# A change to a kernel

A Trainium2 kernel in raw Bass. Each change is traced through the code before it is run; then its result is given, and at the end why.

## The inputs

From the reference program:

~~~python
kernel_name = 'mk_sandwich_d1_jaxref_r4_bc5a52'
~~~

The reference program's inputs, by name, type and shape:

~~~text
L0_attn_x: float32 [8, 512, 512]
L0_attn_Wq: float32 [512, 512]
L0_attn_bq: float32 [512]
L0_attn_Wk: float32 [128, 512]
L0_attn_bk: float32 [128]
L0_attn_Wv: float32 [128, 512]
L0_attn_bv: float32 [128]
L0_attn_Wo: float32 [512, 512]
L0_attn_bo: float32 [512]
L0_ffn_wa: float32 [512, 16]
L0_ffn_rg: float32 [16, 512, 256]
L0_ffn_rgb: float32 [16, 256]
L0_ffn_rw1: float32 [16, 512, 256]
L0_ffn_rb1: float32 [16, 256]
L0_ffn_rw2: float32 [16, 256, 512]
L0_ffn_rb2: float32 [16, 512]
L0_ffn_sg: float32 [2, 512, 256]
L0_ffn_sgb: float32 [2, 256]
L0_ffn_sw1: float32 [2, 512, 256]
L0_ffn_sb1: float32 [2, 256]
L0_ffn_sw2: float32 [2, 256, 512]
L0_ffn_sb2: float32 [2, 512]
~~~

## The kernel

This version passes the check below. Parts that the changes do not touch are left out, as marked.

~~~python
import numpy as np
import concourse.bass as bass
from concourse import mybir
from contextlib import ExitStack
from itertools import islice, zip_longest
F32 = mybir.dt.float32
F32R = mybir.dt.float32r
BF16 = mybir.dt.bfloat16
I32 = mybir.dt.int32
ALU = mybir.AluOpType
ACT = mybir.ActivationFunctionType
AX = mybir.AxisListType
B, T, D = 8, 512, 512
NQ, NKV, HD, GROUP = 16, 4, 32, 4
E, F, SH = 16, 256, 2
NT = B * T // 128
# ... lines 17 to 26 left out
    def wait_ge(self, sem, value):
        if value > self.seen.get(id(sem), 0):
            self.seen[id(sem)] = value
            self.e.wait_ge(sem, value)
class Tally:
    def __init__(self, sem):
        self.sem, self.n = sem, 0
    def up(self, by=1):
# ... lines 35 to 48 left out
class Banks:
    def __init__(self, first, n):
        self.first, self.n, self.at = first, n, -1
        self.busy, self.had = [False] * n, [None] * n
    def take(self, step):
        self.at += 1
        while self.busy[self.at % self.n]:
            assert not all(self.busy)
            self.at += 1
        i = self.at % self.n
        before, self.had[i], self.busy[i] = self.had[i], step, True
        return self.first + i, before
    def done(self, bank):
        self.busy[bank - self.first] = False
class Plan:
    def __init__(self):
        self.steps, self.nth, self.counts = [], {}, {}
        self.bank, self.before, self.slot, self.slot_before = {}, {}, {}, {}
    def add(self, *step):
        self.steps.append(step)
        n = self.counts[step[0]] = self.counts.get(step[0], 0) + 1
        self.nth[step] = n
        return step
    def on(self, banks, step, name=None):
        self.bank[step], self.before[step] = banks.take(name or step)
        return self.bank[step]
# ... lines 75 to 84 left out
def plan_attention():
    P = Plan()
# ... lines 87 to 166 left out
    def maxima(b, p):
        def turn(g):
# ... lines 169 to 298 left out
        for x_ in range(SH):
# ... lines 300 to 305 left out
    def zeros(b):
        for n in range(NS * b // (B - 1), NS * (b + 1) // (B - 1)):
            P.add("zero", n)
            yield
# ... lines 310 to 339 left out
        interleave((heads(b, 1), 1), *side)
    interleave((tail(B - 1), 1), (weights, 1))
# ... lines 342 to 390 stand in the diff
            TR.done(P.on(TR, s))
        if 0 <= j < NS:
            s = P.add("rup", j)
            GU.done(P.on(GU, s))
        if 0 <= j - 1 < NS:
            s = P.add("rturn", j - 1)
            TR.done(P.on(TR, s))
        if 0 <= j - 2 < NS:
# ... lines 399 to 405 stand in the diff
    XS = nc.dram_tensor("xs_scratch", [NS * 128, XW], F32, kind="Internal").ap()
    Z = nc.dram_tensor("z_scratch", [NT * 128 + 128, D], F32, kind="Internal").ap()
# ... lines 408 to 410 left out
    PA, PM = plan_attention(), plan_moe()
    ctx = ExitStack()
    with ctx:
        def sem(name):
            return ctx.enter_context(nc.semaphore(name))
        def sems(name, n):
            return [sem(f"{name}{i}") for i in range(n)]
        bank = [ctx.enter_context(nc.psum_tensor(f"bank{i}", [128, 512], F32)) for i in range(8)]
# ... lines 419 to 421 left out
        ident = ctx.enter_context(nc.sbuf_tensor("ident", [128, 128], F32))
        ones = ctx.enter_context(nc.sbuf_tensor("ones", [2, 128], F32R))
        mhalf = ctx.enter_context(nc.sbuf_tensor("mhalf", [128, 4], F32))
        def here():
            return -(-nc.sbuf_base // 32) * 32
# ... lines 427 to 453 left out
        with actx:
            def sb(name, shape, dt=F32):
                return actx.enter_context(nc.sbuf_tensor(name, shape, dt))
# ... lines 457 to 472 left out
            Pt = sb("P", [128, NP, 512])
# ... lines 474 to 507 left out
            at = low + 5 * 12288
# ... lines 509 to 512 left out
            wst = nc.alloc_sbuf_tensor_at("wst", [128, 3072], F32, offset=low)
            ws = nc.alloc_sbuf_tensor_at("ws", [128, SH, 2, 3072], F32R, offset=low + 12288)
            assert low + 12288 + SH * 24576 <= mid
        fctx = ExitStack()
        with fctx:
            def sb2(name, shape, dt=F32):
                return fctx.enter_context(nc.sbuf_tensor(name, shape, dt))
            assert here() == low
            sb2("taken", [128, 5 * 3072])
# ... lines 522 to 539 stand in the diff
            ohj = sb2("ohj", [48, 2, 128], F32R)
            pidx = sb2("pidx", [48, 1])
            wd = sb2("wd", [128, 2, NT, 2])
            own = sb2("own", [128, 80])
            wcol = sb2("wcol", [128, 8])
            pcol = sb2("pcol", [128, 4])
# ... lines 546 to 553 left out
        NG = NT // 4
# ... lines 555 to 562 left out
        out_g = out.rearrange("b t d -> (b t) d").rearrange("(g p i) d -> g p (i d)", g=NG, p=128)
        def group(v, g, lo=0, hi=4):
            return v[:, 4 * g + lo:4 * g + hi, :].rearrange("p t d -> p (t d)")
        comb_dve, wd_pool, m_dve, up_pool = sem("comb_dve"), sem("wd_pool"), sem("m_dve"), sem("up_pool")
        rank_pe, cnt_pe, rank_dve, route_dve = sem("rank_pe"), sem("cnt_pe"), sem("rank_dve"), sem("route_dve")
        io_pool = sem("io_pool")
# ... lines 569 to 575 stand in the diff
        take_pe, xg_act, idx_dve, ohj_dve = sem("take_pe"), sem("xg_act"), sem("idx_dve"), sem("ohj_dve")
        rup_pe, rgl_act, rh_dve = sem("rup_pe"), sem("rgl_act"), sem("rh_dve")
        rturn_pe, hr_act, rdown_pe, yo_dve = sem("rturn_pe"), sem("hr_act"), sem("rdown_pe"), sem("yo_dve")
        d_zg, d_o = sems("d_zg", 4), sem("d_o")
        f_sum, f_psum, f_mean, f_rs, f_x1, f_out = sem("f_sum"), sem("f_psum"), sem("f_mean"), sem("f_rs"), sem("f_x1"), sem("f_out")
        read_by = {"xT": (xT_lo, "xTlo"), "max": (max_dve, "max"), "maxT": (mT_act, "mTcp"), "rb": (yn_dve, "ynm"),
                   "wo": (x1_dve, "x1"), "xnT": (xt_lo, "xtlo"), "rt": (lg_act, "lg"), "lgT": (af_act, "af"), "s": (s_exp, "s")}
        def bank_free(w, step):
            was = PA.before[step]
            if was is None:
                return
            if was[0] == "v":
                w.wait_ge(v_act, was[1] + 1)
            elif was[0] == "k":
                w.wait_ge(rope_in, 5 * was[1] + 1)
            elif was[0] == "qh":
                w.wait_ge(rope_in, 5 * was[1] + 2 + 2 * was[2] + was[3])
# ... lines 593 to 599 stand in the diff
            if was is None:
# ... lines 601 to 608 stand in the diff
            if b == B - 1 and i % 2:
                return 1, i // 2, xrb, x1b, xnb, xt2b, bst5, mv5, nb5, rs5
# ... lines 611 to 628 left out
        def attention_over(w):
# ... lines 630 to 633 left out
            w.wait_ge(w_dve, 6 * SH)
            w.wait_ge(d_zf, 16 * (NS - 1))
            for R, n in ((0, NT - 2), (1, 2)):
# ... lines 637 to 642 stand in the diff
                    "wk": (2, lambda h: wk_s[:, h, :, :].rearrange("p a b -> p (a b)")),
                    "wq": (3, lambda h: wq_s[:, h, :, :].rearrange("p a b -> p (a b)")),
                    "wo": (4, lambda h: wo_s[:, h, :, :].rearrange("p a b -> p (a b)")),
                    "wa": (5, lambda h: wa_s[:, h, :, :].rearrange("p a b -> p (a b)"))}
# ... lines 647 to 663 left out
        def _(e):
# ... lines 665 to 670 left out
            e.dma_start(bv_a, bv).then_inc(ld[6], 16)
            for name, src in (("wo", wo), ("wa", wa)):
                e.dma_start(staged[name], src).then_inc(ld[wload_of[name][0]], 16)
            e.dma_start(bo_a, bo).then_inc(ld[7], 16)
            e.dma_start(xn0[:, :], sel).then_inc(ld[8], 16)
# ... lines 676 to 684 left out
            for step in PA.steps:
# ... lines 686 to 733 left out
                elif kind == "xtlo":
# ... lines 735 to 737 left out
                    e.dma_start(XT[4 * b + i], xt2[:, :, :].bitcast(F32).rearrange("p a b -> p (a b)")).then_inc(d_s3[R], 16)
# ... lines 739 to 748 left out
                elif kind == "wload":
                    x_, = a
                    if x_ == 0:
                        first_region_free(w)
                    else:
                        w.wait_ge(w_dve, 6 * x_)
# ... lines 755 to 780 stand in the diff
            load(1)
            load_rows(0)
            load_rows(1)
            def fetch_rows(j):
# ... lines 785 to 791 stand in the diff
                    else:
                        w.wait_ge(take_pe, j - 3)
                        w.wait_ge(idx_dve, j - 3)
                    e.dma_start(xr3[:, s, :], XS[128 * j:128 * j + 128, :]).then_inc(d_xr2[s], 16)
            def fetch_w(j):
                if j < NS:
                    w.wait_ge(route_dve, 9)
# ... lines 799 to 805 stand in the diff
                    e.dma_start(ring[:, bass.ds(sl, 1), 0:2048], w1[bass.ds(ex + SH, 1)], cond=fl).then_inc(d_wr[j % 8], 16)
                    e.dma_start(ring[:, bass.ds(sl, 1), 2048:3072], w2[bass.ds(ex + SH, 1)], cond=fl).then_inc(d_wr[j % 8], 16)
# ... lines 808 to 822 stand in the diff
                        for j in range(NSLOT):
                            if j < 4:
                                fetch_rows(j)
                            fetch_w(j)
# ... lines 827 to 832 stand in the diff
            w.wait_ge(rdown_pe, NS)
# ... lines 834 to 851 left out
            e.wait_ge(d_o, 16 * 2 * NG)
        @block.scalar
        def _(e):
            w = Once(e)
            def split_hi(name):
                n, dst = wload_of[name]
                w.wait_ge(ld[n], 16)
                e.activation(dst(0), staged[name], ACT.Copy).then_inc(act_ld, 1)
            def bias(dst, a_, q, n, load, before, minus):
                row = rc[0:2, 0, 0:n]
                w.wait_ge(load, 16)
                if before:
                    w.wait_ge(act_ld, before)
                e.activation(row, a_, ACT.Copy).then_inc(act_ld, 1)
# ... lines 866 to 872 left out
            for step in PA.steps:
# ... lines 874 to 969 left out
                elif kind == "xn":
                    R, n, xr, x1, xn, xt2, bs_, mv_, nb_, rs_ = resources(*a)
                    w.wait_ge(rs2_, nth("xn", a))
                    if tile_before(*a):
                        was = tile_before(*a)
                        w.wait_ge(xnT_pe, nth("xnT", was))
                        w.wait_ge(d_s2[resources(*was)[0]], 16 * n)
                    elif R:
                        first_region_free(w)
                    else:
                        w.wait_ge(act_ld, SPLITS["sel"][0])
                    e.activation(xn[:, :], x1[:, :], ACT.Identity, scale=rs_[:, 0:1], bias=nb_[:, 0:1]).then_inc(xn_act, 1)
                elif kind == "xthi":
# ... lines 983 to 989 left out
                    e.activation(xt2[:, 0, :], bank[PA.bank[("xnT", *a)]][:, :], ACT.Copy).then_inc(xt_hi, 1)
                elif kind == "lg":
# ... lines 992 to 995 left out
                    e.activation(lg[:, n % 2, :], bank[PA.bank[("rt", *a)]][0:E, 0:128], ACT.Copy).then_inc(lg_act, 1)
                elif kind == "af":
# ... lines 998 to 1001 left out
                    e.activation(af[:, i, :], bank[PA.bank["lgT", b, i]][:, 0:E], ACT.Exp, scale=-1.0).then_inc(af_act, 1)
                elif kind == "wsplit":
                    x_, j = a
                    c_ = slice(512 * j, 512 * (j + 1))
                    if x_ == 0 and j == 0:
                        first_region_free(w)
# ... lines 1008 to 1065 stand in the diff
                e.activation(x1s[:, t, :], x1s[:, t, :], ACT.Identity, bias=nb3[:, t:t + 1]).then_inc(f_x1, 1)
        @block.vector
        def _(e):
            w = Once(e)
            chain = Tally(dve_own)
            def split_lo(name, hi):
                dst = wload_of[name][1]
                w.wait_ge(act_ld, hi)
                e.tensor_tensor(dst(1), staged[name], dst(0), ALU.subtract).then_inc(dve_ld, 1)
# ... lines 1075 to 1078 left out
            e.tensor_tensor(bv_q, bv_a, rc[0:2, 0, 0:128], ALU.subtract).then_inc(dve_ld, 1)
            e.memset(ones[:, :].bitcast(F32), 1.0).then_inc(dve_const, 1)
# ... lines 1081 to 1090 left out
            def rope_second(pb, rb_, bb, tab_, n):
                for j in range(2):
                    w.wait_ge(dve_own, chain.n)
                    e.scalar_tensor_tensor(tmp[0:n, :], pb[rb_, :], bb, tab_[rb_, 1 - j, :], ALU.add, ALU.mult).then_inc(
# ... lines 1095 to 1108 left out
            for step in PA.steps:
# ... lines 1110 to 1190 left out
                    e.tensor_tensor(y, y, bank[PA.bank["rb", b, qh, p]][:, :].rearrange("p (h q) -> p h q", h=2), ALU.mult).then_inc(yn_dve, 1)
# ... lines 1192 to 1205 left out
                elif kind == "x1":
# ... lines 1207 to 1210 left out
                    if tile_before(*a):
                        was = tile_before(*a)
# ... lines 1213 to 1227 left out
                elif kind == "ch":
# ... lines 1229 to 1235 left out
                    if n < 2:
# ... lines 1237 to 1242 left out
                        e.tensor_tensor(kk[:, :, :], kk[:, :, :], iw[:, :, :], ALU.mult).then_inc(dve_own, chain.up())
# ... lines 1244 to 1249 left out
                        if n == 0:
                            i.then_inc(dve_own, chain.up())
                            e.scalar_tensor_tensor(
                                af[:, :, :].rearrange("p a b -> p (a b)"), kk[:, :, :].rearrange("p a b -> p (a b)"), -4.0,
                                af[:, :, :].rearrange("p a b -> p (a b)"), ALU.mult, ALU.add).then_inc(ch_dve, 1)
# ... lines 1255 to 1258 left out
                    else:
# ... lines 1260 to 1263 left out
                        for n in range(2):
                            e.tensor_tensor(pp[:, n, :, :], pp[:, n, :, :], rr[:, :, :], ALU.mult).then_inc(dve_own, chain.up())
# ... lines 1266 to 1268 left out
                elif kind == "wsplit":
                    x_, j = a
                    c_ = slice(512 * j, 512 * (j + 1))
                    w.wait_ge(w_act, 6 * x_ + j + 1)
                    e.tensor_tensor(ws[:, x_, 1, c_], wst[:, c_], ws[:, x_, 0, c_], ALU.subtract).then_inc(w_dve, 1)
            attention_over(w)
            def done():
                w.wait_ge(dve_own, chain.n)
# ... lines 1277 to 1282 stand in the diff
            ca, cb, rk = fl[:, 0:512], fl[:, 512:1024], fl[:, 1024:1536]
            cmp_, io, sm = fl[:, 1536:2816], wr[:, 1, 0:1280], wr[:, 1, 1280:2048]
            v3 = lambda a_: a_.rearrange("p (t e) -> p t e", e=E)
# ... lines 1286 to 1296 stand in the diff
            te, ta, tc, be = sm[:, 0:16], sm[:, 16:32], sm[:, 32:48], sm[:, 48:64]
            ej = sm[:, 128:208]
            fg, ga, gb = sm[0:1, 208:288], sm[0:1, 288:368], sm[0:1, 368:448]
            flip = [ca, cb]
            def scan(n, st_, size, src, dst):
                done()
                e.tensor_tensor(dst[:, n:size], src[:, n:size], src[:, 0:size - n], ALU.add).then_inc(dve_own, chain.up())
                e.tensor_copy(dst[:, 0:n], src[:, 0:n]).then_inc(dve_own, chain.up())
            def route(j):
                if j == 1:
                    w.wait_ge(rank_pe, 1)
                    e.tensor_copy(rk, bank[PM.bank["route", 0]][:, :]).then_inc(rank_dve, 1)
                    w.wait_ge(cnt_pe, 1)
                    e.tensor_copy(ca, bank[PM.bank["count"]][:, :]).then_inc(rank_dve, 1)
                    w.wait_ge(rank_dve, 2)
                    e.tensor_tensor(rk, rk, ca, ALU.subtract).then_inc(dve_own, chain.up())
# ... lines 1313 to 1316 left out
                elif j == 7:
# ... lines 1318 to 1322 left out
                    e.tensor_tensor(c3, ne.rearrange("p (e o) -> p e o", o=1).to_broadcast([128, E, 32]),
                                    io[:, 0:512].rearrange("p (e j) -> p e j", e=E), ALU.is_gt).then_inc(dve_own, chain.up())
# ... lines 1325 to 1374 left out
                elif j == 11:
                    src, dst = flip
                    done()
                    e.tensor_scalar(dst, src, float(NSLOT * 2 + 1), -float(NSLOT), ALU.is_ge, ALU.mult).then_inc(dve_own, chain.up())
# ... lines 1379 to 1381 left out
                    e.tensor_scalar(dst, src, float(NSLOT + 1), -float(NSLOT), ALU.is_ge, ALU.mult).then_inc(dve_own, chain.up())
# ... lines 1383 to 1390 left out
            for step in PM.steps:
                kind, n = step
# ... lines 1393 to 1412 stand in the diff
                        e.tensor_copy(xs[:, s, k, 512:514], wd[:, k, t, :]).then_inc(row_dve, 1)
                elif kind == "take":
# ... lines 1415 to 1421 left out
                    e.tensor_scalar(pcol[:, s:s + 1], xr3[:, s, 513:514], 0.0, own[:, n:n + 1],
                                    ALU.is_equal, ALU.mult).then_inc(dve_own, chain.up())
# ... lines 1424 to 1430 left out
                elif kind == "rup":
                    q = n % 2
# ... lines 1433 to 1439 stand in the diff
                    if n >= 3:
                        w.wait_ge(d_ys[o], 16 * (n // 3))
                    e.tensor_scalar(yo[:, o, :], bank[PM.bank[step]][:, :], wcol[:, m:m + 1], None, ALU.mult).then_inc(yo_dve, 1)
            def last(g):
                for t in range(4 * g, 4 * g + 4):
                    w.wait_ge(f_rs, g + 1)
                    w.wait_ge(f_x1, t + 1)
                    e.scalar_tensor_tensor(zf[:, t, :], zf[:, t, :], rs3[:, t:t + 1], x1s[:, t, :], ALU.mult, ALU.add).then_inc(f_out, 1)
# ... lines 1448 to 1462 left out
        def _(e):
            w = Once(e)
            chain = Tally(pool_own)
            e.memset(ident[:, :], 0.0).then_inc(pool_const, 1)
# ... lines 1467 to 1573 left out
            def add(g):
                if g < NG:
                    w.wait_ge(d_zg[g % 4], 32 * (g // 4 + 1))
                    for i in range(2, 4):
                        e.tensor_tensor(zf[:, 4 * g + i, :], zf[:, 4 * g + i, :], zx[:, 4 * (g % 4) + i, :], ALU.add).then_inc(f_psum, 1)
# ... lines 1579 to 1591 left out
        def _(e):
            w = Once(e)
            def products(ps, n, lhs, rhs, first=True, last=True):
                for k in range(n):
                    for j, (a_, b_) in enumerate(SPLIT):
                        m = e.matmul(ps, lhs(a_, k), rhs(b_, k), start=first and k == 0 and j == 0, stop=last and k == n - 1 and j == 2)
                return m
# ... lines 1599 to 1605 left out
            for step in PA.steps:
# ... lines 1607 to 1628 left out
                elif kind == "k":
# ... lines 1630 to 1632 left out
                    m = products(bank[PA.bank[step]][:, :], 1, lambda a_, _: wk_s[:, a_, k, :], lambda a_, _: xT[:, a_, k, :],
                                 first=k == 0, last=k == 3)
# ... lines 1635 to 1676 left out
                elif kind == "pv":
                    b, p, qh, kc = a
                    n, last = 2 * p + qh, kc == 2 * qh + 1
# ... lines 1680 to 1713 left out
                elif kind == "wo":
                    b, i, k = a
                    ps, q0 = bank[PA.bank[step]][:, :], 128 * (i % 2)
                    if k == 0:
                        w.wait_ge(ynr_lo, nth("ynlo", (b, i // 2, 1)))
                        w.wait_ge(dve_ld, SPLITS["bo"][1])
                        w.wait_ge(act_ld, SPLITS["bo"][0])
# ... lines 1721 to 1723 left out
                    if k == 3:
                        e.matmul(ps, ones[0:2, :], bo_s[0:2, :], start=False, stop=True).then_inc(wo_pe, 1)
# ... lines 1726 to 1732 left out
                elif kind == "rt":
# ... lines 1734 to 1736 left out
                    products(ps[0:E, 0:128], 4, lambda a_, k: wa_s[:, a_, k, :], lambda a_, k: xt2[:, a_, k * 128:(k + 1) * 128]).then_inc(rt_pe, 1)
                elif kind == "lgT":
                    w.wait_ge(lg_act, nth("lg", a))
                    bank_free(w, step)
                    e.transpose(bank[PA.bank[step]][:, 0:E], lg[:, nth("lg", a) % 2, :], ident[0:E, 0:E]).then_inc(lgT_pe, 1)
            attention_over(w)
            reg = {}
            for step in PM.steps:
                kind, n = step
                if kind == "route" and n == 0:
                    mb_ = wr[:, 1, 2048:2304].bitcast(BF16)
                    w.wait_ge(m_dve, 1)
                    w.wait_ge(up_pool, 3)
# ... lines 1750 to 1788 stand in the diff
                    w.wait_ge(d_xr2[s], 16 * (n // 4 + 1))
                    moe_bank_free(w, step)
                    for k in range(4):
                        m = e.transpose(ps[:, k * 128:(k + 1) * 128], xr3[:, s, k * 128:(k + 1) * 128], ident[:, :])
# ... lines 1793 to 1795 left out
                elif kind == "rup":
                    q, ps = n % 2, bank[PM.bank[step]]
                    w.wait_ge(xg_act, n + 1)
                    w.wait_ge(d_wr[n % 8], 32 * (n // 8 + 1))
                    moe_bank_free(w, step)
                    for k in range(4):
# ... lines 1802 to 1808 stand in the diff
                    w.wait_ge(rh_dve, n + 1)
                    moe_bank_free(w, step)
                    for k in range(2):
                        m = e.transpose(ps[:, k * 128:(k + 1) * 128], hb[:, q, k * 128:(k + 1) * 128], ident[:, :])
                    m.then_inc(rturn_pe, 1)
                elif kind == "rdown":
                    q, ps = n % 2, bank[PM.bank[step]]
# ... lines 1816 to 1822 stand in the diff
def kernel(**inputs):
    import concourse.bacc as bacc
    from concourse.bass_utils import run_bass_kernel_spmd
    a = {k: np.asarray(v) for k, v in inputs.items()}
    A = "L0_attn_"
    S = "L0_ffn_"
    def halves(w, heads):
        return w.reshape((heads, 2, 16) + w.shape[1:])
    def chunks(w):
        return np.ascontiguousarray(w.reshape(-1, 128, w.shape[-1]).transpose(1, 0, 2).reshape(128, -1))
    wq = halves(a[A + "Wq"], 16).reshape(2, 8, 2, 16, D).transpose(0, 2, 3, 1, 4).reshape(512, D)
    bq = halves(a[A + "bq"], 16).reshape(2, 8, 2, 16).transpose(0, 2, 3, 1).reshape(4, 128)
    wk = halves(a[A + "Wk"], 4).transpose(1, 2, 0, 3).reshape(128, D)
    bk = halves(a[A + "bk"], 4).transpose(1, 2, 0).reshape(128, 1)
# ... lines 1837 to 1839 left out
    sel = np.zeros((128, 4, 128), np.float32)
    for n in range(4):
        for c in range(128):
            sel[32 * (c // 32) + n, n, c] = 1.0
    wo = a[A + "Wo"].T.reshape(2, 2, 2, 2, 32, 512).transpose(0, 3, 1, 2, 4, 5).reshape(512, 512)
    def two(v):
        return np.ascontiguousarray(np.broadcast_to(v[..., None, :], v.shape[:-1] + (2, v.shape[-1])))
# ... lines 1847 to 1862 stand in the diff
    arrays, args = {}, []
    for name, v in ins.items():
        v = np.ascontiguousarray(v)
        arrays["in_" + name] = v
        args.append(nc.dram_tensor("in_" + name, v.shape, mybir.dt.from_np(v.dtype), kind="ExternalInput").ap())
    args.append(nc.dram_tensor("out_0", (B, T, D), mybir.dt.float32, kind="ExternalOutput").ap())
# ... lines 1869 to 1871 left out
~~~

## The check

Each version is built for the chip and then run in the instruction-level simulator with its race detector on. The run must end, and the outputs must be finite and agree with the reference within bounds. A version can fail by a data race, a semaphore race, a deadlock, NaN or inf, wrong values, a read of memory that it has not written, or a refusal by the build. The simulator fills memory that was never written with NaN and refuses most reads of bytes that still belong to an earlier tile.

## Change 1, to the kernel above

~~~diff
--- before.py
+++ after.py
@@ -342,49 +342,43 @@
     return P
 def plan_moe():
     P = Plan()
-    GU, TR, OU = Banks(0, 3), Banks(3, 2), Banks(5, 3)
-    N = SH * NT
+    PAIRS, TR, OU = Banks(0, 2), Banks(7, 1), Banks(4, 3)
+    N = 2 * SH * NT // 4
     def router():
         s = P.add("route", 0)
-        P.on(GU, s, "rank")
-        P.bank["count"], P.before["count"] = GU.take("count")
+        P.on(OU, s, "rank")
+        P.bank["count"], P.before["count"] = OU.take("count")
         yield
         P.add("route", 1)
-        GU.done(P.bank[s])
-        GU.done(P.bank["count"])
+        OU.done(P.bank[s])
+        OU.done(P.bank["count"])
         yield
         for j in range(2, 14):
             P.add("route", j)
             yield
     def shared():
-        for n in range(N + 2):
+        for n in range(N + 4):
             if n < N:
                 s = P.add("up", n)
-                GU.done(P.on(GU, s))
-            if 0 <= n - 1 < N:
-                s = P.add("turn", n - 1)
+                PAIRS.done(P.on(PAIRS, s))
+            if n >= 4:
+                s = P.add("cT", n - 4)
                 TR.done(P.on(TR, s))
-            if 0 <= n - 2 < N:
-                m = n - 2
-                if m % SH == 0:
-                    s = P.add("cT", m // SH)
-                    TR.done(P.on(TR, s))
-                    P.on(OU, ("down", m), ("out", m // SH))
-                else:
-                    P.bank["down", m] = P.bank["down", m - 1]
-                P.add("down", m)
-                if m % SH == SH - 1:
-                    OU.done(P.bank["down", m])
+                s = P.add("down", n - 4)
+                OU.done(P.on(OU, s))
             yield
     def spread():
         for t in range(NT):
-            while ("down", SH * t + SH - 1) not in P.nth or ("route", 8) not in P.nth:
+            while ("down", t) not in P.nth or ("route", 8) not in P.nth:
                 yield
             P.add("spread", t)
             yield
     route = router()
     next(route)
     interleave((route, 1), (shared(), 1), (spread(), 1))
+    GU, TR, OU = Banks(0, 3), Banks(3, 2), Banks(5, 3)
+    for banks in (GU, TR, OU):
+        banks.had = ["shared"] * banks.n
     for j in range(-1, NS + 2):
         if j + 1 < NS:
             s = P.add("take", j + 1)
@@ -399,7 +393,7 @@
             s = P.add("rdown", j - 2)
             OU.done(P.on(OU, s))
     return P
-def program(nc, x, wq, bq, wk, bk, wv, bv, wo, bo, wa, w1, b1, w2, b2, rb, trig, trigk, sel, out):
+def program(nc, x, wq, bq, wk, bk, wv, bv, wo, bo, wa, w1, w2, b1c, b2k, rb, trig, trigk, sel, out):
     XT = nc.dram_tensor("xt_scratch", [NT, 128, 1024], F32, kind="Internal").ap()
     XN = nc.dram_tensor("xn_scratch", [NT * 128 + 128, D], F32, kind="Internal").ap()
     X1 = nc.dram_tensor("x1_scratch", [NT, 128, D], F32, kind="Internal").ap()
@@ -522,18 +516,20 @@
             wr = sb2("wr", [128, 3, 3072])
             ring = nc.alloc_sbuf_tensor_at("ring", [128, NSLOT, 3072], F32, offset=low + 12288)
             x1s = sb2("x1s", [128, NT, 512])
+            at = here() - NT * 2048
+            xt = nc.alloc_sbuf_tensor_at("xt", [128, 2, 4, 1024], F32R, offset=at)
+            hT = nc.alloc_sbuf_tensor_at("hT", [128, 2, 4, 2, 512], F32R, offset=at + 2 * 16384)
             comb = sb2("comb", [128, NT, E])
-            bs = sb2("bs", [2, SH, 1024], F32R)
+            comb3 = sb2("comb3", [128, NT, 80], F32R)
+            b1_s = sb2("b1_s", [128, SH, 4])
+            b2_s = sb2("b2_s", [80, 512], F32R)
             rb_s = sb2("rb_s", [48, 512], F32R)
-            b2r = sb2("b2r", [16, 512])
-            xg = nc.alloc_sbuf_tensor_at("xg", [128, 2, 1024], F32, offset=here())
-            xt = sb2("xt", [128, 2, 1024], F32R)
+            xg = sb2("xg", [128, 2, 512])
             xs = sb2("xs", [128, 2, 2, XW])
-            gl = sb2("gl", [128, 2, 256])
-            hb = sb2("hb", [128, 2, 256])
-            hr = nc.alloc_sbuf_tensor_at("hr", [128, 2, 2, 256], F32, offset=here())
-            hT = sb2("hT", [128, 2, 2, 256], F32R)
-            cT = sb2("cT", [16, 2, 128])
+            gl = sb2("gl", [128, 2, 512])
+            hb = sb2("hb", [128, 2, 512])
+            hr = sb2("hr", [128, 2, 256])
+            cT = sb2("cT", [80, 2, 128], F32R)
             pos = sb2("pos", [128, 2, NT], I32)
             tab = sb2("tab", [1, 3, 80], I32)
             ohs = sb2("ohs", [48, 80])
@@ -569,7 +565,7 @@
         d_b, b_act, b_dve = sem("d_b"), sem("b_act"), sem("b_dve")
         d_xt, d_xs, d_sc = sems("d_xt", 2), sems("d_xs", 2), sems("d_sc", 2)
         up_pe, gl_act, h_dve = sem("up_pe"), sem("gl_act"), sem("h_dve")
-        turn_pe, hT_hi, hT_lo = sem("turn_pe"), sem("hT_hi"), sem("hT_lo")
+        hT_hi, hT_lo, comb_act, comb_lo = sem("hT_hi"), sem("hT_lo"), sem("comb_act"), sem("comb_lo")
         cT_pe, cT_act, down_pe, zs_dve, row_dve = sem("cT_pe"), sem("cT_act"), sem("down_pe"), sem("zs_dve"), sem("row_dve")
         d_zs, d_x1 = sems("d_zs", 3), sem("d_x1")
         d_wr, d_xr2, d_ys = sems("d_wr", 8), sems("d_xr2", 4), sems("d_ys", 3)
@@ -593,7 +589,7 @@
             else:
                 sem_, reader = read_by[was[0]]
                 w.wait_ge(sem_, PA.nth[(reader, *(was[1:3] if was[0] == "wo" else was[1:]))])
-        moe_read_by = {"up": h_dve, "turn": hT_lo, "cT": cT_act, "out": zs_dve, "take": xg_act, "rup": rh_dve,
+        moe_read_by = {"up": h_dve, "cT": cT_act, "down": zs_dve, "take": xg_act, "rup": rh_dve,
                        "rturn": hr_act, "rdown": yo_dve}
         def moe_bank_free(w, step):
             was = PM.before[step]
@@ -601,8 +597,10 @@
                 return
             if was in ("rank", "count"):
                 w.wait_ge(rank_dve, 2)
-            elif was[0] == "out":
-                w.wait_ge(zs_dve, was[1] + 1)
+            elif was == "shared":
+                w.wait_ge(h_dve, 4 * NG)
+                w.wait_ge(cT_act, NT)
+                w.wait_ge(zs_dve, NT)
             else:
                 w.wait_ge(moe_read_by[was[0]], PM.nth[was])
         def resources(b, i):
@@ -637,6 +635,8 @@
                 w.wait_ge(d_s1[R], 16 * n)
                 w.wait_ge(d_s2[R], 16 * n)
                 w.wait_ge(d_s3[R], 16 * n)
+        def unit(n):
+            return n // 4, n % 4 // 2, n % 2
         def row_table(j):
             return j % 4, j % 2, j % 3, j % 8
         wload_of = {"wv": (1, lambda h: wv_s[:, h, :, :].rearrange("p a b -> p (a b)")),
@@ -755,26 +755,20 @@
                     e.dma_start(wst[:, 0:2048], w1[x_]).then_inc(d_w, 16)
                     e.dma_start(wst[:, 2048:3072], w2[x_]).then_inc(d_w, 16)
             attention_over(w)
-            bw = wst[0:2, 0:1024]
-            for x_ in range(SH):
-                if x_:
-                    w.wait_ge(b_act, 3 * x_)
-                e.dma_start(bw[:, 0:512], b1[x_]).then_inc(d_b, 16)
-                e.dma_start(bw[:, 512:1024], b2[x_]).then_inc(d_b, 16)
-            w.wait_ge(b_act, 3 * SH)
+            e.dma_start(b1_s[:, :, :].rearrange("p a b -> p (a b)"), b1c).then_inc(d_b, 16)
+            e.dma_start(wst[0:80, 512:1024], b2k).then_inc(d_b, 16)
             e.dma_start(wst[0:48, 0:512], rb).then_inc(d_b, 16)
-            e.dma_start(b2r[:, :], b2[SH:SH + E, 0, :]).then_inc(d_b, 16)
-            def load(t):
-                if t < NT:
-                    if t >= 2:
-                        w.wait_ge(up_pe, SH * (t - 1))
-                    e.dma_start(xt[:, t % 2, :].bitcast(F32), XT[t]).then_inc(d_xt[t % 2], 16)
+            def load(g):
+                if g < NG:
+                    if g >= 2:
+                        w.wait_ge(up_pe, 4 * (g - 1))
+                    for i in range(4):
+                        e.dma_start(xt[:, g % 2, i, :].bitcast(F32), XT[4 * g + i]).then_inc(d_xt[g % 2], 16)
             def load_rows(t):
                 if t < NT:
                     s = t % 2
                     if t >= 2:
                         w.wait_ge(d_sc[s], 32 * (t // 2))
-                        w.wait_ge(zs_dve, t - 1)
                     for n in range(2):
                         e.dma_start(xs[:, s, n, 0:512], rows_of(XN, t)).then_inc(d_xs[s], 16)
             load(0)
@@ -785,7 +779,7 @@
                 if j < NS:
                     s = j % 4
                     if j < 4:
-                        w.wait_ge(down_pe, SH * NT)
+                        w.wait_ge(down_pe, NT)
                         w.wait_ge(zs_dve, NT)
                         w.wait_ge(d_sc[0], 16 * NT)
                         w.wait_ge(d_sc[1], 16 * NT)
@@ -799,7 +793,7 @@
                     if j >= NSLOT:
                         w.wait_ge(rdown_pe, j - NSLOT + 1)
                     elif j >= 3:
-                        w.wait_ge(down_pe, SH * NT)
+                        w.wait_ge(down_pe, NT)
                     ex = e.value_load(tab[0:1, 0, j:j + 1], min_val=0, max_val=E - 1)
                     sl = e.value_load(tab[0:1, 1, j:j + 1], min_val=0, max_val=NSLOT - 1)
                     fl = e.value_load(tab[0:1, 2, j:j + 1], min_val=0, max_val=1)
@@ -808,15 +802,16 @@
             started = False
             for step in PM.steps:
                 kind, n = step
-                if kind == "up" and n % SH == SH - 1:
-                    load(n // SH + 2)
+                if kind == "up" and n % 4 == 3:
+                    load(n // 4 + 2)
                 elif kind == "spread":
+                    load_rows(n + 2)
+                elif kind == "down":
                     w.wait_ge(zs_dve, n + 1)
                     if n == 0:
                         for v in tables:
                             e.dma_start(rows_of(v, NT), zs[:, 0, :]).then_inc(d_zs[0], 16)
                     e.dma_start(rows_of(Z, n), zs[:, n % 3, :]).then_inc(d_zs[n % 3], 16)
-                    load_rows(n + 2)
                 elif kind == "take":
                     if not started:
                         started = True
@@ -827,6 +822,7 @@
                     fetch_rows(n + 4)
                     if n % 8 == 4 and n // 8 < NG:
                         g = n // 8
+                        w.wait_ge(down_pe, NT)
                         e.dma_start(group(x1s, g), X1_g[g]).then_inc(d_x1, 16)
                 elif kind == "rdown":
                     fetch_w(n + NSLOT)
@@ -1008,58 +1004,48 @@
                     w.wait_ge(d_w, 32 * (x_ + 1))
                     e.activation(ws[:, x_, 0, c_], wst[:, c_], ACT.Copy).then_inc(w_act, 1)
             attention_over(w)
-            bw = wst[0:2, 0:1024]
-            for x_ in range(SH):
-                w.wait_ge(d_b, 32 * (x_ + 1))
-                e.activation(bs[:, x_, :], bw, ACT.Copy).then_inc(b_act, 1)
-                w.wait_ge(b_dve, x_ + 1)
-                e.activation(bs[:, x_, :], wst[0:2, 1024:2048], ACT.Copy).then_inc(b_act, 1)
-                w.wait_ge(b_act, 3 * x_ + 2)
-                e.activation(bs[0:1, x_, :], bw[0:1, :], ACT.Copy).then_inc(b_act, 1)
-            w.wait_ge(d_b, 32 * SH + 32)
+            w.wait_ge(d_b, 48)
+            e.activation(b2_s[:, :], wst[0:80, 512:1024], ACT.Copy).then_inc(b_act, 1)
             e.activation(rb_s[:, :], wst[0:48, 0:512], ACT.Copy).then_inc(b_act, 1)
-            w.wait_ge(b_dve, SH + 1)
-            e.activation(rb_s[32:48, :], wst[32:48, 512:1024], ACT.Copy).then_inc(b_act, 1)
+            w.wait_ge(comb_dve, 2)
+            for c in (0, 32):
+                e.activation(comb3[:, :, c:c + E], comb[:, :, :], ACT.Copy).then_inc(comb_act, 1)
             for step in PM.steps:
                 kind, n = step
                 if kind == "up":
+                    g, x_, f = unit(n)
                     w.wait_ge(up_pe, n + 1)
                     if n >= 2:
                         w.wait_ge(h_dve, n - 1)
-                    e.activation(gl[:, n % 2, :], bank[PM.bank[step]][:, 0:256], ACT.Gelu).then_inc(gl_act, 1)
-                elif kind == "turn":
-                    w.wait_ge(turn_pe, n + 1)
-                    if n >= 2:
-                        w.wait_ge(down_pe, n - 1)
-                    e.activation(hT[:, n % 2, 0, :], bank[PM.bank[step]][:, 0:256], ACT.Copy).then_inc(hT_hi, 1)
+                    e.activation(gl[:, n % 2, :], bank[2 * PM.bank[step]][:, :], ACT.Gelu, bias=b1_s[:, x_, f:f + 1]).then_inc(gl_act, 1)
+                    w.wait_ge(h_dve, n + 1)
+                    if g >= 2:
+                        w.wait_ge(down_pe, 4 * (g - 1))
+                    e.activation(hT[:, g % 2, n % 4, 0, :], hb[:, n % 2, :], ACT.Copy).then_inc(hT_hi, 1)
                 elif kind == "cT":
                     w.wait_ge(cT_pe, n + 1)
                     if n >= 2:
-                        w.wait_ge(down_pe, SH * (n - 1))
-                    e.activation(cT[:, n % 2, :], bank[PM.bank[step]][0:16, 0:128], ACT.Copy).then_inc(cT_act, 1)
+                        w.wait_ge(down_pe, n - 1)
+                    e.activation(cT[:, n % 2, :], bank[PM.bank[step]][0:80, 0:128], ACT.Copy).then_inc(cT_act, 1)
                 elif kind == "take":
                     q = n % 2
                     w.wait_ge(take_pe, n + 1)
                     if n >= 2:
                         w.wait_ge(rup_pe, n - 1)
-                    else:
-                        w.wait_ge(up_pe, SH * NT)
-                    e.activation(xg[:, q, 0:512], bank[PM.bank[step]][:, :], ACT.Copy).then_inc(xg_act, 1)
+                    e.activation(xg[:, q, :], bank[PM.bank[step]][:, :], ACT.Copy).then_inc(xg_act, 1)
                 elif kind == "rup":
                     q = n % 2
                     w.wait_ge(rup_pe, n + 1)
-                    w.wait_ge(h_dve, SH * NT)
+                    w.wait_ge(h_dve, 4 * NG)
                     if n >= 2:
                         w.wait_ge(rh_dve, n - 1)
-                    e.activation(gl[:, q, :], bank[PM.bank[step]][:, 0:256], ACT.Gelu).then_inc(rgl_act, 1)
+                    e.activation(gl[:, q, 0:256], bank[PM.bank[step]][:, 0:256], ACT.Gelu).then_inc(rgl_act, 1)
                 elif kind == "rturn":
                     q = n % 2
                     w.wait_ge(rturn_pe, n + 1)
                     if n >= 2:
                         w.wait_ge(rdown_pe, n - 1)
-                    else:
-                        w.wait_ge(down_pe, SH * NT)
-                    e.activation(hr[:, q, 0, :], bank[PM.bank[step]][:, 0:256], ACT.Copy).then_inc(hr_act, 1)
+                    e.activation(hr[:, q, :], bank[PM.bank[step]][:, 0:256], ACT.Copy).then_inc(hr_act, 1)
             w.wait_ge(d_x1, 16 * NG)
             for t in range(NT):
                 w.wait_ge(f_rs, t // 4 + 1)
@@ -1277,6 +1263,7 @@
             e.tensor_tensor(comb[:, :, :], oh[:, 0, :, :], pwb(0), ALU.mult).then_inc(dve_own, chain.up())
             e.tensor_tensor(cmb2[:, :, :], oh[:, 1, :, :], pwb(1), ALU.mult).then_inc(dve_own, chain.up())
             done()
+            e.memset(comb3[:, :, :].bitcast(F32), 0.0).then_inc(comb_dve, 1)
             e.tensor_tensor(comb[:, :, :], comb[:, :, :], cmb2[:, :, :], ALU.add).then_inc(comb_dve, 1)
             e.tensor_copy(wd[:, :, :, 0], pw[:, :, :]).then_inc(dve_own, chain.up())
             fl = wr[:, 0, :]
@@ -1286,11 +1273,15 @@
             mb_ = wr[:, 1, 2048:2304].bitcast(BF16)
             e.tensor_tensor(mb_, oh[:, 0, :, :].rearrange("p t e -> p (t e)"),
                             oh[:, 1, :, :].rearrange("p t e -> p (t e)"), ALU.add).then_inc(m_dve, 1)
-            for x_ in range(SH):
-                w.wait_ge(b_act, 3 * x_ + 1)
-                e.tensor_tensor(wst[0:2, 1024:2048], wst[0:2, 0:1024], bs[:, x_, :], ALU.subtract).then_inc(b_dve, 1)
-            w.wait_ge(b_act, 3 * SH + 1)
-            e.tensor_tensor(wst[32:48, 512:1024], wst[32:48, 0:512], rb_s[32:48, :], ALU.subtract).then_inc(b_dve, 1)
+            w.wait_ge(b_act, 1)
+            e.tensor_tensor(b2_s[32:64, :], wst[32:64, 512:1024], b2_s[32:64, :], ALU.subtract).then_inc(b_dve, 1)
+            w.wait_ge(b_act, 2)
+            e.tensor_tensor(rb_s[32:48, :], wst[32:48, 0:512], rb_s[32:48, :], ALU.subtract).then_inc(b_dve, 1)
+            w.wait_ge(comb_dve, 1)
+            for c in (E, 32 + E):
+                e.memset(comb3[:, :, c:c + SH].bitcast(F32), 1.0).then_inc(comb_lo, 1)
+            w.wait_ge(comb_act, 1)
+            e.tensor_tensor(comb3[:, :, 64:64 + E], comb[:, :, :], comb3[:, :, 0:E], ALU.subtract).then_inc(comb_lo, 1)
             e.memset(xs[:, :, :, 514:XW], 0.0).then_inc(dve_own, chain.up())
             e.memset(ohs[:, :], 0.0).then_inc(dve_own, chain.up())
             e.memset(ohj[:, :, :].bitcast(F32), 0.0).then_inc(dve_own, chain.up())
@@ -1393,20 +1384,24 @@
                 if kind == "route":
                     route(n)
                 elif kind == "up":
+                    g, x_, f = unit(n)
                     w.wait_ge(gl_act, n + 1)
                     if n >= 2:
-                        w.wait_ge(turn_pe, n - 1)
-                    e.tensor_tensor(hb[:, n % 2, :], bank[PM.bank[step]][:, 256:512], gl[:, n % 2, :], ALU.mult).then_inc(h_dve, 1)
-                elif kind == "turn":
+                        w.wait_ge(hT_hi, n - 1)
+                        w.wait_ge(hT_lo, n - 1)
+                    e.scalar_tensor_tensor(hb[:, n % 2, :], bank[2 * PM.bank[step] + 1][:, :], b1_s[:, x_, 2 + f:3 + f], gl[:, n % 2, :],
+                                           ALU.add, ALU.mult).then_inc(h_dve, 1)
                     w.wait_ge(hT_hi, n + 1)
-                    e.tensor_tensor(hT[:, n % 2, 1, :], bank[PM.bank[step]][:, 0:256], hT[:, n % 2, 0, :], ALU.subtract).then_inc(hT_lo, 1)
-                elif kind == "down" and n % SH == SH - 1:
-                    t, s = n // SH, (n // SH) % 2
+                    e.tensor_tensor(hT[:, g % 2, n % 4, 1, :], hb[:, n % 2, :], hT[:, g % 2, n % 4, 0, :], ALU.subtract).then_inc(hT_lo, 1)
+                elif kind == "down":
+                    t = n
                     w.wait_ge(down_pe, n + 1)
-                    w.wait_ge(d_xs[s], 32 * (t // 2 + 1))
                     if t >= 3:
                         w.wait_ge(d_zs[t % 3], 16 * (t // 3 + 2 * (t % 3 == 0)))
                     e.tensor_copy(zs[:, t % 3, :], bank[PM.bank[step]][:, :]).then_inc(zs_dve, 1)
+                elif kind == "spread":
+                    t, s = n, n % 2
+                    w.wait_ge(d_xs[s], 32 * (t // 2 + 1))
                     w.wait_ge(wd_pool, 2)
                     w.wait_ge(dve_own, 1)
                     for k in range(2):
@@ -1433,7 +1428,10 @@
                     w.wait_ge(rgl_act, n + 1)
                     if n >= 2:
                         w.wait_ge(rturn_pe, n - 1)
-                    e.tensor_tensor(hb[:, q, :], bank[PM.bank[step]][:, 256:512], gl[:, q, :], ALU.mult).then_inc(rh_dve, 1)
+                    else:
+                        w.wait_ge(hT_hi, 4 * NG)
+                        w.wait_ge(hT_lo, 4 * NG)
+                    e.tensor_tensor(hb[:, q, 0:256], bank[PM.bank[step]][:, 256:512], gl[:, q, 0:256], ALU.mult).then_inc(rh_dve, 1)
                 elif kind == "rdown":
                     s, q, o, m = row_table(n)
                     w.wait_ge(rdown_pe, n + 1)
@@ -1750,39 +1748,31 @@
                     e.matmul(bank[PM.bank[step]][:, :], upper[:, :], mb_, start=True, stop=True).then_inc(rank_pe, 1)
                     e.matmul(bank[PM.bank["count"]][:, :], one_b[:, :], mb_, start=True, stop=True).then_inc(cnt_pe, 1)
                 elif kind == "up":
-                    t, x_ = divmod(n, SH)
-                    s, ps = t % 2, bank[PM.bank[step]]
-                    w.wait_ge(d_xt[s], 16 * (t // 2 + 1))
-                    w.wait_ge(b_act, 3 * SH)
+                    g, x_, f = unit(n)
+                    w.wait_ge(d_xt[g % 2], 64 * (g // 2 + 1))
                     moe_bank_free(w, step)
-                    products(ps[:, :], 4, lambda a_, k: xt[:, s, 512 * a_ + 128 * k:512 * a_ + 128 * k + 128],
-                             lambda a_, k: ws[:, x_, a_, 512 * k:512 * k + 512], last=False)
-                    e.matmul(ps[:, :], ones[0:2, :], bs[0:2, x_, 0:512], start=False, stop=True).then_inc(up_pe, 1)
-                elif kind == "turn":
+                    for j in range(2):
+                        c = 128 * f + 256 * j
+                        m = products(bank[2 * PM.bank[step] + j][:, :].rearrange("p (i q) -> p i q", i=4), 4,
+                                     lambda a_, k: ws[:, x_, a_, 512 * k + c:512 * k + c + 128],
+                                     lambda a_, k: xt[:, g % 2, :, 512 * a_ + 128 * k:512 * a_ + 128 * k + 128])
+                    m.then_inc(up_pe, 1)
+                elif kind == "cT":
+                    w.wait_ge(comb_act, 2)
+                    w.wait_ge(comb_lo, 3)
+                    moe_bank_free(w, step)
+                    e.transpose(bank[PM.bank[step]][0:80, 0:128], comb3[:, n, :].bitcast(F32), ident[:, :]).then_inc(cT_pe, 1)
+                elif kind == "down":
+                    g, i = divmod(n, 4)
                     ps = bank[PM.bank[step]]
-                    w.wait_ge(h_dve, n + 1)
+                    w.wait_ge(hT_lo, 4 * g + 4)
                     moe_bank_free(w, step)
-                    for k in range(2):
-                        m = e.transpose(ps[:, k * 128:(k + 1) * 128], hb[:, n % 2, k * 128:(k + 1) * 128], ident[:, :])
-                    m.then_inc(turn_pe, 1)
-                elif kind == "cT":
-                    w.wait_ge(comb_dve, 1)
-                    moe_bank_free(w, step)
-                    e.transpose(bank[PM.bank[step]][0:16, 0:128], comb[:, n, :], ident[:, :]).then_inc(cT_pe, 1)
-                elif kind == "down":
-                    t, x_ = divmod(n, SH)
-                    ps = bank[PM.bank[step]]
-                    w.wait_ge(hT_lo, n + 1)
-                    if x_ == 0:
-                        moe_bank_free(w, step)
-                    products(ps[:, :], 2, lambda a_, k: hT[:, n % 2, a_, 128 * k:128 * k + 128],
-                             lambda a_, k: ws[:, x_, a_, 2048 + 512 * k:2048 + 512 * k + 512], first=x_ == 0, last=False)
-                    m = e.matmul(ps[:, :], ones[0:2, :], bs[0:2, x_, 512:1024], start=False, stop=False)
-                    if x_ == SH - 1:
-                        w.wait_ge(cT_act, t + 1)
-                        w.wait_ge(d_b, 32 * SH + 32)
-                        m = e.matmul(ps[:, :], cT[:, t % 2, :], b2r[:, :], start=False, stop=True)
-                    m.then_inc(down_pe, 1)
+                    for x_ in range(SH):
+                        products(ps[:, :], 2, lambda a_, k: hT[:, g % 2, 2 * x_ + k, a_, 128 * i:128 * i + 128],
+                                 lambda a_, k: ws[:, x_, a_, 2048 + 512 * k:2048 + 512 * k + 512], first=x_ == 0, last=False)
+                    w.wait_ge(cT_act, n + 1)
+                    w.wait_ge(b_dve, 1)
+                    e.matmul(ps[:, :], cT[0:80, n % 2, :], b2_s[0:80, :], start=False, stop=True).then_inc(down_pe, 1)
                 elif kind == "take":
                     s, q, _, m = row_table(n)
                     ps = bank[PM.bank[step]]
@@ -1802,7 +1792,7 @@
                         e.matmul(ps[:, :].rearrange("p (o n) -> p o n", o=1), xg[:, q, 128 * k:128 * k + 128],
                                  ring[:, bass.ds(reg[n], 1), 512 * k:512 * k + 512], start=k == 0, stop=False)
                     w.wait_ge(ohj_dve, 2 * n + 2)
-                    w.wait_ge(b_act, 3 * SH + 2)
+                    w.wait_ge(b_dve, 2)
                     e.matmul(ps[:, :], ohj[:, q, :], rb_s[:, :], start=False, stop=True).then_inc(rup_pe, 1)
                 elif kind == "rturn":
                     q, ps = n % 2, bank[PM.bank[step]]
@@ -1816,7 +1806,7 @@
                     w.wait_ge(hr_act, n + 1)
                     moe_bank_free(w, step)
                     for k in range(2):
-                        m = e.matmul(ps[:, :].rearrange("p (o n) -> p o n", o=1), hr[:, q, 0, 128 * k:128 * k + 128],
+                        m = e.matmul(ps[:, :].rearrange("p (o n) -> p o n", o=1), hr[:, q, 128 * k:128 * k + 128],
                                      ring[:, bass.ds(reg[n], 1), 2048 + 512 * k:2048 + 512 * k + 512], start=k == 0, stop=k == 1)
                     m.then_inc(rdown_pe, 1)
                     del reg[n]
@@ -1847,16 +1837,20 @@
     cat = np.concatenate
     w1 = cat([cat([a[S + "sg"], a[S + "rg"]]), cat([a[S + "sw1"], a[S + "rw1"]])], axis=2)
     w2 = cat([a[S + "sw2"], a[S + "rw2"]])
-    b1 = cat([cat([a[S + "sgb"], a[S + "rgb"]]), cat([a[S + "sb1"], a[S + "rb1"]])], axis=1)
-    b2 = cat([a[S + "sb2"], a[S + "rb2"]])
+    b1c = cat([a[S + "sgb"], a[S + "sb1"]], axis=1).reshape(SH * 4, 128).T
+    b2k = np.zeros((80, 512), np.float32)
+    for c in (0, 32, 64):
+        b2k[c:c + E] = a[S + "rb2"]
+    for c in (E, 32 + E):
+        b2k[c:c + SH] = a[S + "sb2"]
     rb = np.zeros((48, 512), np.float32)
-    rb[0:16] = rb[32:48] = b1[SH:]
+    rb[0:16] = rb[32:48] = cat([a[S + "rgb"], a[S + "rb1"]], axis=1)
     ins = {
         "x": a[A + "x"],
         "wq": chunks(wq.T), "bq": bq.T, "wk": chunks(wk.T), "bk": bk,
         "wv": chunks(a[A + "Wv"].T), "bv": two(a[A + "bv"]), "wo": chunks(wo), "bo": two(a[A + "bo"]),
         "wa": chunks(a[S + "wa"]),
-        "w1": np.stack([chunks(w) for w in w1]), "b1": two(b1), "w2": np.stack([chunks(w) for w in w2]), "b2": two(b2), "rb": rb,
+        "w1": np.stack([chunks(w) for w in w1]), "w2": np.stack([chunks(w) for w in w2]), "b1c": b1c, "b2k": b2k, "rb": rb,
         "trig": np.repeat(cs, 8, axis=0), "trigk": np.tile(np.repeat(cs, 4, axis=0), (2, 1, 1)), "sel": sel.reshape(128, 512),
     }
     nc = bacc.Bacc("TRN2", target_bir_lowering=False, num_devices=1)
~~~

### Trace

1. Hunks in order.
- `plan_moe`: shared phase gets `PAIRS` (pairs 0/1 and 2/3), `TR` bank 7, `OU` banks 4-6; rank/count move to `OU`; N = 32; `had = "shared"` seeds the routed banks.
- `program` arguments: b1, b2 become b1c, b2k.
- Buffers: `xt` and `hT` overlay `x1s`; `comb3`, `b1_s`, `b2_s` are new; `xg` and `hr` stand alone; `gl` and `hb` double.
- Semaphores: `turn_pe` goes; `comb_act`, `comb_lo` come.
- `moe_bank_free` and `unit`; the sync loads; the ACT, DVE and PE bodies; the host arrays.

2. Space. Removed or resized, old: bs 8192, b2r 2048, xt 8192, gl 2048, hb 2048, hT 4096, cT 1024, which is 27648. New: comb3 32·80·4 = 10240, b1_s 32, b2_s 2048, xg 4096, gl 4096, hb 4096, hr 2048, cT 1024, which is 27680. The growth is 32 bytes per partition. The full total cannot be formed because lines 546-553 are left out.

3. Overlay. `x1s` is 32·2048 = 65536 bytes, so `at = here() - NT * 2048` is its start. `xt` takes 2·4·1024·4 = 32768 and `hT`, at `at + 2 * 16384`, takes 2·4·2·512·4 = 32768, ending exactly at the end of `x1s`. Could the x1 load land while either is still read? `w.wait_ge(down_pe, NT)` stands before that DMA, and the last down follows every up on PE and the last `hT_lo`. Closed. The early writers into this region come after `attention_over`, whose lines 630-633 are left out.

4. Banks. Rank takes bank 4 and count bank 5. Down 0 takes bank 6; down 1 takes 4 with before = "rank", so it waits for `rank_dve` 2; down 2 takes 5 with "count", the same. Down 3 takes 6 with before ("down", 0), so `zs_dve` >= 1. Up 2 reuses pair 0 and waits for `h_dve` >= 1; that increment follows `gl_act` 1, so both the ACT read of bank 0 and the DVE read of bank 1 are over. cT n waits for `cT_act` >= n. No two engines meet in a bank.

5. Phase change. Are the rebuilt `GU, TR, OU` seen by the generators too early? `interleave` has drained them by then. The first take uses bank 3, once half of a pair; "shared" waits for `h_dve` 32, `cT_act` 32 and `zs_dve` 32. The increments are 32 each: 4·NG = 32 ups, 32 cT, 32 downs. Every routed bank starts covered.

6. Up, n = 0: g=0, x_=0, f=0. PE waits for `d_xt[0]` 64, which is four DMAs of 16. The moving operand is [128,4,128] and the output [128,4,128], 512 columns in one bank. c = 0 for the gate and 256 for the up half. n = 9 gives g=2, x_=0, f=1: c = 128 and 384. n = 31 gives g=7, x_=1, f=1 and `d_xt[1]` 64·4 = 256, the four odd groups. `load(g)` waits for `up_pe` 4(g-1), the last reader of the slot, so no later increment can meet an earlier wait.

7. Biases. `cat([sgb, sb1], axis=1).reshape(8, 128).T` puts gate halves in columns 4x, 4x+1 and up halves in 4x+2, 4x+3. The code reads `f` and `2 + f`. ACT waits for `d_b` 48, the total of three DMAs. DVE reads `b1_s` after `b_act` 1, behind ACT's wait. The DVE instruction has one PSUM input, and its SBUF operands start at partition 0, so it is legal.

8. ACT/DVE handshake. ACT: gelu, wait `h_dve` n+1, write the hi half. DVE: wait `gl_act` n+1, write `hb`, then wait `hT_hi` n+1. Is this a cycle? `h_dve` comes before DVE's wait for `hT_hi`, so it is not. Reuse of `hb` waits for `hT_hi` and `hT_lo` n-1; reuse of `gl` waits for `h_dve` n-1.

9. hT slots. Up 8 overwrites slot 0 after `down_pe` 4. Downs 0-3 lie in loop trips 4-7, before up 8 in trip 8, and of `hT_lo` down 3 needs only 4. Up 28 needs `down_pe` 24; down 23 is in trip 27. The last down, 31, is in trip 35 and waits for `hT_lo` 32. DVE's lo write follows ACT's wait through `hT_hi`. No deadlock.

10. Down layout. `hT[.., 2 * x_ + k, ..]` matches n%4 = 2x+f, and k selects w2 rows 128k. The accumulation starts only at x_=0, k=0, j=0 and stops with the cT product.

11. Combine columns: 0-15 hi, 32-47 hi, 64-79 lo, ones at 16-17 and 48-49. Rows of b2_s: rb2 hi at 0-15, rb2 lo at 32-47, hi at 64-79, sb2 hi at 16-17 and lo at 48-49. The sum is hi·hi + hi·lo + lo·hi for rb2 and hi + lo for sb2. Unused columns are zero from the memset, and unused b2_s rows are zero from `np.zeros`, so nothing unwritten enters.

12. comb3 ordering. The memset raises `comb_dve` to 1 and the add to 2. ACT waits for 2, so both are complete. DVE's memset of ones waits for 1, which must be the memset, since VectorE is strict FIFO by the Trainium skill's PSUM page. The lo subtraction waits for `comb_act` 1, which carries `comb_dve` 2, so its read of `comb` is ordered. ACT's columns and the DVE ones are interleaved but share no byte. PE waits for `comb_act` 2 and `comb_lo` 3, and two memsets plus one subtract give 3.

13. b2_s and rb_s. The lo subtraction on 32:64 waits for `b_act` 1; both inputs start in the same quadrant, which the Trainium skill's VectorE page asks for. rb_s waits for `b_act` 2. PE waits for `b_dve` 1 and 2. The in-place subtract has equal input and output patterns.

14. Removed wait `zs_dve, t - 1` in `load_rows`. Can xs be overwritten early? `d_sc[s]` 32·(t//2) remains; that scatter reads the slot. Pool's row wait is left out, but its step is unchanged. DVE's row write now waits for `d_xs[s]` itself inside "spread".

15. Sync order. "down" waits for `zs_dve` n+1 and stores Z; down 3 on DVE waits for `d_zs[0]` 16·3 = 48: one Z store plus the two table stores, if `tables` has two entries as the constant says.

16. Routed phase. `xg` and `hr` no longer overlay anything, so their dropped waits have nothing to protect. `hb` waits for `hT_hi` and `hT_lo` 32 and `gl` for `h_dve` 32. Ring fetches into ws follow `fetch_rows(0)` and its `down_pe` 32. Pool's left-out lines could hold an old `down_pe` or `comb_dve` count; nothing printed shows one.

17. Weighing: no fault was met. The riskiest new access is `xt`/`hT` inside `x1s`, closed by `w.wait_ge(down_pe, NT)` at one end and `attention_over(w)` at the other. The remaining doubt is in unseen lines and the 32 bytes. The forecast is a pass.

Verdict before the run: it passes the check (chance of passing: 80 in 100).

### Result

The version passed the check.

## Why change 1 passed

A near version deadlocked:

~~~text
DeadlockException: Deadlock detected!
simulate(): machine quiescent with 17 timeline(s) still parked — deadlock:
  core 0 I-11304: parked on SemWait { wait: SyncWait { sync_type: semaphore, id: 198, ant_name: Some("d_xs0"), wait_mode: sem_ge_imm, wait_value: Some(64), wait_reg: None }, receive_overhead_ns: 7 }
  core 0 I-14124: parked on SemWait { wait: SyncWait { sync_type: semaphore, id: 191, ant_name: Some("route_dve"), wait_mode: sem_ge_imm, wait_value: Some(3), wait_reg: None }, receive_overhead_ns: 8 }
[cut]
~~~

From that version to this one:

~~~diff
--- before.py
+++ after.py
@@ -770,5 +770,4 @@
                     if t >= 2:
                         w.wait_ge(d_sc[s], 32 * (t // 2))
-                        w.wait_ge(zs_dve, t - 1)
                     for n in range(2):
                         e.dma_start(xs[:, s, n, 0:512], rows_of(XN, t)).then_inc(d_xs[s], 16)
@@ -807,4 +806,6 @@
                     load(n // 4 + 2)
                 elif kind == "spread":
+                    load_rows(n + 2)
+                elif kind == "down":
                     w.wait_ge(zs_dve, n + 1)
                     if n == 0:
@@ -812,5 +813,4 @@
                             e.dma_start(rows_of(v, NT), zs[:, 0, :]).then_inc(d_zs[0], 16)
                     e.dma_start(rows_of(Z, n), zs[:, n % 3, :]).then_inc(d_zs[n % 3], 16)
-                    load_rows(n + 2)
                 elif kind == "take":
                     if not started:
@@ -1395,10 +1395,12 @@
                     e.tensor_tensor(hT[:, g % 2, n % 4, 1, :], hb[:, n % 2, :], hT[:, g % 2, n % 4, 0, :], ALU.subtract).then_inc(hT_lo, 1)
                 elif kind == "down":
-                    t, s = n, n % 2
+                    t = n
                     w.wait_ge(down_pe, n + 1)
-                    w.wait_ge(d_xs[s], 32 * (t // 2 + 1))
                     if t >= 3:
                         w.wait_ge(d_zs[t % 3], 16 * (t // 3 + 2 * (t % 3 == 0)))
                     e.tensor_copy(zs[:, t % 3, :], bank[PM.bank[step]][:, :]).then_inc(zs_dve, 1)
+                elif kind == "spread":
+                    t, s = n, n % 2
+                    w.wait_ge(d_xs[s], 32 * (t // 2 + 1))
                     w.wait_ge(wd_pool, 2)
                     w.wait_ge(dve_own, 1)
~~~

The riskiest point is where DVE waits for `xs` rows. In the near version it waited in "down": `w.wait_ge(d_xs[s], 32 * (t // 2 + 1))`, which is `d_xs0` 64 at t = 2, the value in the message.

Those rows come from `load_rows(2)`, issued by sync at spread 0. It first waits for `d_sc[0]` 32, the scatters of slot 0. Their lines are left out, but they evidently need routed positions: `spread()` plans nothing before `("route", 8)`.

If `interleave` gives one turn each (its body is left out), down 2 falls in trip 6 and route 8 in trip 7. DVE therefore parked ahead of the route work whose results the scatter needs. The second parked instruction, on `route_dve` 3, is likely Pool's; the message names no engine.

The passing version puts that wait in DVE's "spread", planned after route 8. "down" now needs only `down_pe` and `d_zs`, and sync stores Z at "down" instead of in the step that calls `load_rows`. Load 2 then needs only work that DVE has already passed.

In the kernel before the change the wait also stood in "down". On the same turn count, tile 2's last down came in trip 7, after route 8, so pacing protected it.

The rule comes from the code and the message: an in-order engine must not wait for something that needs its own later instructions.

On a chip. No chip run of this version is shown, and a pass in the simulator leaves that open.

The trace in hindsight. The forecast was right. The sums in step 2 (27648 and 27680), the banks in step 4 and the trips in step 9 recount correctly. Step 14 came nearest: it saw that the row write "now waits for `d_xs[s]` itself inside "spread"", but asked only about overwriting and never followed `d_xs`, `d_sc` and the route steps as a cycle. Step 9 closed deadlock for the `hT` slots alone. Steps 3, 5, 14, 15 and 16 rested partly on left-out lines: `attention_over`, `interleave`, Pool's row wait and the length of `tables`. The pass settles the 32 bytes of growth and shows no fault from a stale count in the unseen lines in this run.

To carry over. When a change makes one plan step come earlier relative to another, follow each wait in that step through the DMA and the other engines' waits, and check that none needs a later instruction of the waiting engine.
